# A change to a kernel

A Trainium2 kernel in raw Bass. Each change is traced through the code before it is run; then its result is given, and at the end why.

## The inputs

The reference program's inputs, by name, type and shape:

~~~text
L0_attn_x: float32 [4, 1024, 128]
L0_attn_Wq: float32 [128, 512]
L0_attn_Wkv: float32 [128, 1024]
L0_attn_Wout: float32 [512, 128]
L0_attn_lambda_q1: float32 [32]
L0_attn_lambda_k1: float32 [32]
L0_attn_lambda_q2: float32 [32]
L0_attn_lambda_k2: float32 [32]
L0_attn_gamma: float32 [64]
L0_ffn_sim_matrix: float32 [128, 16]
L0_ffn_gates: float32 [16]
L0_ffn_q_proj: float32 [16, 128, 64]
L0_ffn_k_proj: float32 [16, 128, 64]
L0_ffn_v_proj: float32 [16, 128, 64]
L0_ffn_o_proj: float32 [16, 64, 128]
~~~

## The kernel

This version passes the check below. Parts that the changes do not touch are left out, as marked.

~~~python
import math
from contextlib import ExitStack
import numpy as np
import concourse.bass as bass
from concourse import mybir
F32 = mybir.dt.float32
F16 = mybir.dt.float16
BF16 = mybir.dt.bfloat16
U32 = mybir.dt.uint32
ALU = mybir.AluOpType
ACT = mybir.ActivationFunctionType
AX = mybir.AxisListType
P = 128
B, T, C = 4, 1024, 128
NT = T // P
H, D = 8, 32
DV = 2 * D
G = H // 2
STEPS = B * G
UNITS = 16
ITERS = STEPS // 2
SLOTS = 2 * UNITS
HALF = T // 2
LAMBDA_INIT = 0.8 - 0.6 * math.exp(-0.3)
QSCALE = D ** -0.5
RMS_EPS = 1e-8
LN_EPS = 1e-5
TRANS_LAG = 3
SCALE_V = 768
DVE_COPIES = ()
RMS_AFTER = 4
PV_LAG = 11
PV_END = PV_LAG + NT - 1
COPY_LAG = PV_END
ROWS_LAG = COPY_LAG + 1
STAT_LAG = ROWS_LAG + 1
NORM_LAG = STAT_LAG + 3
COLS_LAG = NORM_LAG + 1
PROJECT_LAG = COLS_LAG + 1
TAIL_SLOTS = PROJECT_LAG + 3
PROJ_SLOTS = {4: ("v1", 0), 5: ("k0", 1), 7: ("k1", 1), 12: ("v0", 1), 13: ("q0", 2), 15: ("q1", 2)}
PARTS = ("q0", "q1", "k0", "k1", "v0", "v1")
AHEAD = [("q0", 0), ("q1", 0), ("k0", 0), ("k1", 0), ("v0", 0), ("q0", 1), ("q1", 1)]
E, DE = 16, 64
MASKED = -1e30
GATE_LEAST = 1e-12
PART2_LAG = 3
POOL_BATCHES, DVE_BATCHES = (0, 1), (2, 3)
LN_ORDER = (2, 0, 3, 1)
RSQ_SHIFT = 2.0 ** 30
RSQ_LEAST = 2.0 ** -64
def unit_of(s):
    j, u = divmod(s, UNITS)
    return j, j % 2, u // 8, (u // 4) % 2, u % 4, u % 8
def present(half, first, last):
    return not (first and half < 0) and not (last and half > 3)
def half_at(s, lag, first, last):
    half, rest = divmod(s - lag, 8)
    return half if rest == 0 and present(half, first, last) else None
def misc_fill(s, first, last):
    for stage, lag in (("rows", ROWS_LAG), ("cols", COLS_LAG), ("project", PROJECT_LAG)):
        if (s - lag) % 8 == 0:
            half = half_at(s, lag, first, last)
            return None if half is None else (stage, half)
    if s % UNITS not in PROJ_SLOTS or (first and s < 0):
        return None
    part, ahead = PROJ_SLOTS[s % UNITS]
    step = s // UNITS + ahead
    return None if last and step > 1 else (part, step)
def misc_fill_before(s, first, last):
    for r in range(s - 1, s - UNITS - 1, -1):
        if first and r < 0:
            return ("q1", 1)
        if found := misc_fill(r, first, last):
            return found
def block_kernel(nc, x, wq, wkv, wout, lq1, lk1, lq2, lk2, gamma, sim, gates, eq, ek, ev, eo, out):
    ctx = ExitStack()
    with ctx:
        stack_of = {"memory": ctx}
        def sb(name, shape, dt=F32):
            return stack_of["memory"].enter_context(nc.sbuf_tensor(name, shape, dt))
        def ps(name, shape, dt=F32):
            return stack_of["memory"].enter_context(nc.psum_tensor(name, shape, dt))
        def sem(name):
            return ctx.enter_context(nc.semaphore(name))
        resid = sb("resid", [P, B * NT, C])
        xnT = sb("xnT", [P, B * T])
        wo_sb = sb("wo_sb", [P, G, C])
        gcol = sb("gcol", [P, 1])
        ident = sb("ident", [P, P])
        lam_in = sb("lam_in", [P, 4, D])
        lam_pr = sb("lam_pr", [P, 2, D])
        lam = sb("lam", [P, 6])
        stat = sb("stat", [P, 8, NT])
        simn = sb("simn", [P, E])
        sgate = sb("sgate", [P, E])
        small = sb("small", [P, 8, E])
# ... lines 98 to 104 left out
        xg = sb("xg", [P, 2, T])
        wg = sb("wg", [P, 2, 3, P])
        split = sb("split", [P, 4, T], F16)
        qa = sb("qa", [P, 2, 4, T], F16)
        ka = sb("ka", [P, 2, 4, T], F16)
        v_sb = sb("v_sb", [P, 2, NT, P])
        prob1 = sb("prob1", [P, 4, T])
        prob2 = sb("prob2", [P, 2, T])
        probT = sb("probT", [P, 2, NT, 2, HALF])
# ... lines 114 to 121 left out
        attn_n = sb("attn_n", [P, 4, 2, DV])
        attn_nT = sb("attn_nT", [P, 4, P])
        tl = sb("tl", [P, 12, 8])
        xc = probT[:, 0, 0:2, :, :].rearrange("p a b c -> p (a b c)")[:, 0:T]
        xsq = probT[:, 0, 2:4, :, :].rearrange("p a b c -> p (a b c)")[:, 0:T]
        xn = probT[:, 0, 4:6, :, :].rearrange("p a b c -> p (a b c)")[:, 0:T]
        score_ps = ps("score_ps", [P, 2, T])
        trans_ps = ps("trans_ps", [P, 2, 512])
        attn_ps = ps("attn_ps", [P, HALF])
        misc_ps = ps("misc_ps", [P, 512])
        part1.close()
        stack_of["memory"] = ctx
        ew = sb("ew", [P, E, 3 * DE])
        eow = sb("eow", [P, E // 2, C])
# ... lines 136 to 162 left out
        qk_ps = ps("qk_ps", [P, 1024], F16)
        o2_ps = ps("o2_ps", [P, 512])
        y_ps = ps("y_ps", [P, 512])
        x_in, w_in, const_in = sem("x_in"), sem("w_in"), sem("const_in")
        ident_ok, lam_ok, wo_ok, lam_chain, lam_exp = (sem(n) for n in ("ident_ok", "lam_ok", "wo_ok", "lam_chain", "lam_exp"))
        ln_v, ln_sq, ln_y, ln_T, ln_evA, ln_evV = (sem(n) for n in ("ln_v", "ln_sq", "ln_y", "ln_T", "ln_evA", "ln_evV"))
        step_in = (sem("step_in_even"), sem("step_in_odd"))
        stacked = {"q": sem("q_stacked"), "k": sem("k_stacked")}
        filled = {part: sem("filled_" + part) for part in PARTS}
        high_ok = {"q": sem("q_high_ok"), "k": sem("k_high_ok")}
        low_ok = {"q": sem("q_low_ok"), "k": sem("k_low_ok")}
        v_ok, scaled_P, scaled_V = sem("v_ok"), sem("scaled_P"), sem("scaled_V")
        score_ok, max_ok, exp_ok, rec_ok, c_ok, mix_ok = (sem(n) for n in ("score_ok", "max_ok", "exp_ok", "rec_ok", "c_ok", "mix_ok"))
        trans_ok, pv_ok, attnT_ok = (sem(n) for n in ("trans_ok", "pv_ok", "attnT_ok"))
        probT_ok = (sem("probT_ok_0"), sem("probT_ok_1"))
# ... lines 178 to 189 left out
            "xs", "xT_ps", "xT_A", "xT_V", "qkv", "hi", "lo", "kv_read", "kv_first", "qkt_ps", "qkt", "s", "max", "exp",
            "pT_ps", "pT_A", "pT_V", "pv", "rec", "mx", "mT_ps", "mT_A", "mT_V", "y", "y_done"))
        stored = [sem("stored0"), sem("stored1")]
        LNV = 10
        C2V = 10
        GNORM, GEXP = 8, 20
        def gate_ps(n, half):
            return (t_ps[:, half, :], s2_ps[:, half * 512:(half + 1) * 512])[n % 2]
        def misc_free(eng, s, it, first, last):
            kind, which = misc_fill_before(s, first, last)
            if kind in PARTS:
                read(eng, kind, 2 * it + which)
            elif kind == "rows":
                eng.wait_ge(attn_copied, 2 * (4 * it + which + 1))
            elif kind == "cols":
                eng.wait_ge(attn_nT_ok, 4 * it + which + 1)
            else:
                eng.wait_ge(resid_ok, 4 * it + which + 1)
        def read(eng, part, j):
            eng.wait_ge(v_ok if part[0] == "v" else low_ok[part[0]], 2 * j + int(part[1]) + 1)
        def copied_by_dve(s):
            return s % 8 in DVE_COPIES
        def copy_probT(eng, copy, it, s, n, bank, first, last):
# ... lines 213 to 219 left out
            copy(probT[:, half % 2, 4 * bank:4 * bank + 4, u // 4, (u % 4) * P:(u % 4 + 1) * P],
                 trans_ps[:, bank, :].rearrange("p (k q) -> p k q", k=4)).then_inc(probT_ok[bank], 1)
        block = ctx.enter_context(nc.Block())
        @block.sync
        def _(sp):
            for b in range(B):
                sp.dma_start(resid[:, b * NT:(b + 1) * NT, :],
                             x[b].rearrange("(t p) c -> p t c", p=P)).then_inc(x_in, 16)
            for n, v in enumerate((lq1, lk1, lq2, lk2)):
                sp.dma_start(lam_in[:, n, :], v.rearrange("(a d) -> a d", a=1).to_broadcast([P, D])).then_inc(const_in, 16)
            sp.dma_start(gcol[0:DV, :], gamma.rearrange("(d a) -> d a", a=1)).then_inc(const_in, 16)
            sp.dma_start(gcol[DV:P, :], gamma.rearrange("(d a) -> d a", a=1)).then_inc(const_in, 16)
            sp.dma_start(wo_sb[:, :, :], wout.rearrange("(g p) c -> p g c", p=P)).then_inc(const_in, 16)
            sp.dma_start(simn[:, :], sim).then_inc(const2_in, 16)
            sp.dma_start(sgate[:, :], gates.rearrange("(a e) -> a e", a=1).to_broadcast([P, E])).then_inc(const2_in, 16)
            out_rows = out.rearrange("b (t p) c -> p (b t) c", p=P)
            def load_step(par, token0, column0):
                for n, w in enumerate((wq[:, bass.ds(column0, P)], wkv[:, bass.ds(column0, P)],
                                       wkv[:, bass.ds(column0 + H * DV, P)])):
                    sp.dma_start(wg[:, par, n, :], w).then_inc(step_in[par], 16)
                sp.dma_start(xg[:, par, :], xnT[:, bass.ds(token0, T)]).then_inc(step_in[par], 16)
            def stack(kind, par, j, scored=None):
                dst, base, order = {"q": (qa, 0, (0, 0, 1, 1)), "k": (ka, 2, (0, 1, 0, 1))}[kind]
                halves, tiles = 2 * (j + 1), None if scored is None else 2 * scored
                sp.wait_ge(low_ok[kind], halves)
                if scored is not None:
                    sp.wait_ge(score_ok, tiles)
                for row, part in enumerate(order):
                    for sub in range(4):
                        sp.dma_start(dst[D * row:D * row + D, par, sub, :],
                                     split[D * sub:D * sub + D, base + part, :]).then_inc(stacked[kind], 16)
            sp.wait_ge(ln_evA, B)
            sp.wait_ge(ln_evV, B)
            load_step(0, 0, 0)
            load_step(1, 0, P)
            stack("q", 0, 0)
            stack("k", 0, 0)
            stack("q", 1, 1)
            def two_steps(it, first, last):
                for k in range(2):
                    j = 2 * it + k
                    if not last:
                        token0, column0 = (j + 2) // G * T, (j + 2) % G * P
                        sp.wait_ge(filled["v1"], j + 1)
                        load_step(k, token0, column0)
                    if not (last and k == 1):
                        stack("k", (k + 1) % 2, j + 1, None if first and k == 0 else UNITS * j)
                    if not last:
                        stack("q", k, j + 2, UNITS * (j + 1))
            two_steps(0, True, False)
            with sp.Fori(1, ITERS - 1) as it:
                two_steps(it, False, False)
            two_steps(ITERS - 1, False, True)
            sp.wait_ge(resid_ok, 2 * STEPS)
            for n, w in enumerate((eq, ek, ev)):
                sp.dma_start(ew[:, :, n * DE:(n + 1) * DE], w.rearrange("e c d -> c e d")).then_inc(experts_in, 16)
            for half in range(2):
                sp.dma_start(eow[half * DE:(half + 1) * DE, :, :],
                             eo.rearrange("(g two) d c -> two d g c", two=2)[half]).then_inc(experts_in, 16)
            def store(tile, r):
                sp.wait_ge(y_done, tile + 1)
                sp.dma_start(out_rows[:, bass.ds(tile, 1), :], yo[:, r:r + 1, :]).then_inc(stored[r], 16)
# ... lines 282 to 287 left out
        def _(pool):
# ... lines 289 to 305 left out
            for i in (identb, identh):
                pool.affine_select(out=i[:, :], in_=i[:, :], compare_op=ALU.not_equal, fill=1.0, base=0,
                                   pattern=[[-1, P]], channel_multiplier=1).then_inc(mask_ok, 1)
            def mix(n, u):
                pool.wait_ge(c_ok, n + 1)
                pool.tensor_tensor(prob2[:, u % 2, SCALE_V:T], prob2[:, u % 2, SCALE_V:T],
                                   ccol[:, u % 2:u % 2 + 1].to_broadcast([P, T - SCALE_V]), ALU.mult).then_inc(scaled_P, 1)
                pool.wait_ge(scaled_P, n + 1)
                pool.wait_ge(scaled_V, n + 1)
                pool.tensor_tensor(prob1[:, u, :], prob1[:, u, :], prob2[:, u % 2, :], ALU.add).then_inc(mix_ok, 1)
            def rms(h):
                pool.wait_ge(stat_ok, 2 * (h + 1))
                pool.tensor_tensor(tl[:, 2, :], tl[:, 1, :], tl[:, 1, :], ALU.mult).then_inc(rms_v, 1)
                pool.wait_ge(rms_v, 4 * h + 1)
                pool.tensor_tensor(tl[:, 3, :], tl[:, 2, :], tl[:, 0, :], ALU.mult).then_inc(rms_v, 1)
                pool.wait_ge(rms_v, 4 * h + 2)
                pool.tensor_tensor(tl[:, 4, :], tl[:, 3, :], rms_const[:, 0:1].to_broadcast([P, 8]), ALU.pow).then_inc(rms_v, 1)
                pool.wait_ge(rms_v, 4 * h + 3)
                pool.tensor_tensor(tl[:, 5, :], tl[:, 4, :], rms_const[:, 1:2].to_broadcast([P, 8]), ALU.add).then_inc(rms_v, 1)
            def units(h, tail):
                for u in range(8):
                    mix(8 * h + u, u % 4)
                    if tail and u == RMS_AFTER:
                        rms(h - 2)
# ... lines 330 to 332 left out
                units(h, True)
            rms(2 * STEPS - 2)
            rms(2 * STEPS - 1)
            def tokens(ap):
                return ap.unsqueeze(2).to_broadcast([P, NT, C])
            pool.wait_ge(resid_ok, 2 * STEPS)
            pool.wait_ge(g_mean, 1)
            for b in POOL_BATCHES:
                pool.tensor_tensor(x2c[:, b * NT:(b + 1) * NT, :], resid[:, b * NT:(b + 1) * NT, :],
                                   tokens(gs[:, 1, b * NT:(b + 1) * NT]), ALU.add).then_inc(g_cP, 1)
            pool.wait_ge(g_cP, 2)
            pool.wait_ge(g_scale, 1)
# ... lines 345 to 361 left out
        @block.tensor
        def _(pe):
            pe.wait_ge(ident_ok, 2)
            def ln_transposes(b):
                pe.wait_ge(ln_v, LNV * (b + 1))
                if b > 0:
                    pe.wait_ge(ln_evA, b)
                    pe.wait_ge(ln_evV, b)
                for t in range(NT):
                    mm = pe.transpose(score_ps[:, 0, t * P:(t + 1) * P], xn[:, t * P:(t + 1) * P], ident[:, :])
                    if t % 4 == 3:
                        mm.then_inc(ln_T, 1)
            for b in range(B):
                ln_transposes(b)
            def proj_fill(part, j, par, pair):
                if part == "q0":
                    pe.wait_ge(step_in[par], 64 * (pair + 1))
                half = int(part[1])
                if part[0] != "v":
                    mm = pe.matmul(misc_ps[:, :], wg[:, par, "qk".index(part[0]), :],
                                   xg[:, par, half * HALF:(half + 1) * HALF], start=True, stop=True)
                else:
                    for t in range(4):
                        tile = half * 4 + t
                        mm = pe.matmul(misc_ps[:, t * P:(t + 1) * P], xg[:, par, tile * P:(tile + 1) * P],
                                       wg[:, par, 2, :], start=True, stop=True)
                mm.then_inc(filled[part], 1)
            before = None
            for part, j in AHEAD:
                if before:
                    read(pe, *before)
                proj_fill(part, j, j, 0)
                before = (part, j)
            def scores(n, s, sub, peeled):
                j, par, half, head, qt, _ = unit_of(s)
                if not (peeled and n < 1):
                    pe.wait_ge(exp_ok, 2 * n - 1 + sub)
                q0 = (half * 4 + qt) * P
                for kh in range(2):
                    mm = pe.matmul(score_ps[:, sub, kh * HALF:(kh + 1) * HALF],
                                   qa[:, par, head * 2 + sub, q0:q0 + P],
                                   ka[:, par, head * 2 + sub, kh * HALF:(kh + 1) * HALF], start=True, stop=True)
                mm.then_inc(score_ok, 1)
            def slots(it, first, last):
                end = SLOTS - 8 + TAIL_SLOTS if last else SLOTS
                if first:
                    pe.wait_ge(stacked["q"], 256)
                    pe.wait_ge(stacked["k"], 256)
                    scores(0, 0, 0, True)
                for s in range(end):
                    n = SLOTS * it + s
# ... lines 413 to 425 left out
                    def values(head):
                        return pe.matmul(attn_ps[head * DV:(head + 1) * DV, :],
                                         v_sb[:, (half // 2) % 2, kt, head * DV:(head + 1) * DV],
                                         probT[:, half % 2, kt, head, :], start=kt == 0, stop=kt == 7)
                    if present(half, first, last):
# ... lines 431 to 435 left out
                        if half % 2 == 0 and kt in (0, 4):
                            pe.wait_ge(v_ok, 2 * (2 * it + half // 2) + kt // 4 + 1)
                        values(0)
                    if s + 1 < SLOTS or not last:
                        if (s + 1) % UNITS == 0:
                            j = 2 * it + (s + 1) // UNITS
                            pe.wait_ge(stacked["q"], 256 * (j + 1))
                            pe.wait_ge(stacked["k"], 256 * (j + 1))
                        scores(n + 1, s + 1, 0, False)
                    if present(half, first, last):
                        values(1).then_inc(pv_ok, 1)
                    fill = misc_fill(s, first, last)
                    if fill:
                        misc_free(pe, s, it, first, last)
                        kind, which = fill
                        if kind in PARTS:
                            proj_fill(kind, 2 * it + which, which % 2, it + which // 2)
                        elif kind == "rows":
                            pe.wait_ge(attnT_ok, 4 * it + which + 1)
                            for t in range(4):
                                mm = pe.transpose(misc_ps[:, t * P:(t + 1) * P], attnT[:, t * P:(t + 1) * P], ident[:, :])
# ... lines 457 to 512 left out
                    def live(lag):
                        return not (first and t < lag) and not (last and t - lag >= NT)
# ... lines 515 to 632 left out
        def _(act):
            act.preload_act_table_set("natural_log_exp_and_others")
            def act_copy(dst, src):
                return act.activation(dst, src, ACT.Copy)
            act.wait_ge(lam_chain, 3)
            act.activation(lam[:, 2:4], lam[:, 0:2], ACT.Exp).then_inc(lam_exp, 1)
            for b in range(B):
                act.wait_ge(ln_v, LNV * b + 3)
                act.activation(xsq, xc, ACT.Square).then_inc(ln_sq, 1)
                act.wait_ge(ln_v, LNV * b + 5)
                act.activation(stat[:, 3, :], stat[:, 2, :], ACT.Ln).then_inc(ln_y, 1)
                act.wait_ge(ln_y, 2 * b + 1)
                act.activation(stat[:, 4, :], stat[:, 3, :], ACT.Exp, scale=-0.5).then_inc(ln_y, 1)
                act.wait_ge(ln_T, 2 * b + 1)
                act.activation(xnT[:, b * T:b * T + HALF], score_ps[:, 0, 0:HALF], ACT.Copy).then_inc(ln_evA, 1)
            def proj_copy(part, j, par, wait_old):
                act.wait_ge(filled[part], j + 1)
                kind, half = part[0], int(part[1])
                if kind != "v":
                    if half == 0 and wait_old:
                        act.wait_ge(stacked[kind], 256 * j)
                    act.activation(split[:, 2 * "qk".index(kind), half * HALF:(half + 1) * HALF], misc_ps[:, :],
                                   ACT.Copy, scale=QSCALE if kind == "q" else 1.0).then_inc(high_ok[kind], 1)
                else:
                    act.activation(v_sb[:, par, half * 4:(half + 1) * 4, :],
                                   misc_ps[:, :].rearrange("p (t d) -> p t d", t=4), ACT.Copy).then_inc(v_ok, 1)
            for part, j in AHEAD:
                proj_copy(part, j, j, j > 0)
            def slots(it, first, last):
                end = SLOTS - 8 + TAIL_SLOTS if last else SLOTS
                for s in range(end):
                    n = SLOTS * it + s
                    def softmax(sub):
                        act.wait_ge(max_ok, 2 * n + sub + 1)
                        if sub == 0 and not (first and s < 4):
                            act.wait_ge(trans_ok, 2 * (n - 3))
                        if sub == 1 and not (first and s < 2):
                            act.wait_ge(mix_ok, n - 1)
                        act.activation(prob2[:, s % 2, :] if sub else prob1[:, s % 4, :], score_ps[:, sub, :], ACT.Exp,
                                       bias=negmax[:, s % 2, sub:sub + 1],
                                       accum_out=sums[:, s // 8, sub, s % 8:s % 8 + 1]).then_inc(exp_ok, 1)
                    if s < SLOTS:
                        softmax(0)
                    copy_probT(act, act_copy, it, s, n, 0, first, last)
                    if s < SLOTS:
                        softmax(1)
                    if not copied_by_dve(s):
                        copy_probT(act, act_copy, it, s, n, 1, first, last)
                    half = half_at(s, COPY_LAG, first, last)
                    if half is not None:
                        act.wait_ge(pv_ok, 8 * (4 * it + half + 1))
                        if not (first and half == 0):
                            act.wait_ge(rows_ok, 4 * it + half)
                        act.activation(attnT[:, :], attn_ps[:, :], ACT.Copy).then_inc(attnT_ok, 1)
                    fill = misc_fill(s, first, last)
                    if fill and fill[0] in PARTS:
                        part, step = fill
                        proj_copy(part, 2 * it + step, step % 2, True)
                    elif fill and fill[0] == "rows":
                        act.wait_ge(rows_ok, 4 * it + fill[1] + 1)
                        act.activation(attn[:, :, :, :].rearrange("p t h d -> p (t h d)"), misc_ps[:, :],
                                       ACT.Copy).then_inc(attn_copied, 1)
                        act.activation(attn_sq[:, :, :, :].rearrange("p t h d -> p (t h d)"), misc_ps[:, :],
                                       ACT.Square, scale=DV ** -0.5).then_inc(attn_copied, 1)
                    elif fill and fill[0] == "cols":
                        act.wait_ge(cols_ok, 4 * it + fill[1] + 1)
                        act.activation(attn_nT[:, :, :].rearrange("p t q -> p (t q)"), misc_ps[:, :],
                                       ACT.Copy).then_inc(attn_nT_ok, 1)
# ... lines 701 to 733 left out
                    def live(lag):
                        return not (first and t < lag) and not (last and t - lag >= NT)
# ... lines 736 to 796 left out
        def _(dve):
# ... lines 798 to 808 left out
            def newton(y, v, t, u, sm, base):
                dve.tensor_tensor(t, v, y, ALU.mult).then_inc(sm, 1)
                dve.wait_ge(sm, base + 1)
                dve.tensor_tensor(u, t, y, ALU.mult).then_inc(sm, 1)
                dve.wait_ge(sm, base + 2)
                dve.tensor_scalar(u, u, -0.5, 1.5, ALU.mult, ALU.add).then_inc(sm, 1)
                dve.wait_ge(sm, base + 3)
            def tiles(ap):
                return ap.rearrange("p (t c) -> p t c", t=NT)
            for b in range(B):
                k = LNV * b
                dve.wait_ge(x_in, 16 * B)
                xb = resid[:, b * NT:(b + 1) * NT, :]
                dve.tensor_reduce(stat[:, 0, :], xb, AX.X, ALU.add).then_inc(ln_v, 1)
                dve.wait_ge(ln_v, k + 1)
                dve.tensor_scalar(stat[:, 1, :], stat[:, 0, :], -1.0 / C, None, ALU.mult).then_inc(ln_v, 1)
                dve.wait_ge(ln_v, k + 2)
                dve.tensor_tensor(tiles(xc), xb, stat[:, 1, :].unsqueeze(2).to_broadcast([P, NT, C]), ALU.add).then_inc(ln_v, 1)
                dve.wait_ge(ln_sq, b + 1)
                dve.tensor_reduce(stat[:, 0, :], tiles(xsq), AX.X, ALU.add).then_inc(ln_v, 1)
                dve.wait_ge(ln_v, k + 4)
                dve.tensor_scalar(stat[:, 2, :], stat[:, 0, :], 1.0 / C, LN_EPS, ALU.mult, ALU.add).then_inc(ln_v, 1)
                dve.wait_ge(ln_y, 2 * b + 2)
                newton(stat[:, 4, :], stat[:, 2, :], stat[:, 5, :], stat[:, 6, :], ln_v, k + 5)
                dve.tensor_tensor(stat[:, 7, :], stat[:, 4, :], stat[:, 6, :], ALU.mult).then_inc(ln_v, 1)
                dve.wait_ge(ln_v, k + 9)
                if b > 0:
                    dve.wait_ge(ln_T, 2 * b)
                dve.tensor_tensor(tiles(xn), tiles(xc), stat[:, 7, :].unsqueeze(2).to_broadcast([P, NT, C]), ALU.mult).then_inc(ln_v, 1)
                dve.wait_ge(ln_T, 2 * b + 2)
                dve.tensor_copy(xnT[:, b * T + HALF:(b + 1) * T], score_ps[:, 0, HALF:T]).then_inc(ln_evV, 1)
            def proj_low(part, j):
                kind, half = part[0], int(part[1])
                dve.wait_ge(high_ok[kind], 2 * j + half + 1)
                cols = slice(half * HALF, (half + 1) * HALF)
                row = 2 * "qk".index(kind)
                dve.scalar_tensor_tensor(out=split[:, row + 1, cols], in0=misc_ps[:, :],
                                         scalar=QSCALE if kind == "q" else 1.0, in1=split[:, row, cols],
                                         op0=ALU.mult, op1=ALU.subtract).then_inc(low_ok[kind], 1)
            for part, j in AHEAD:
                if part[0] != "v":
                    proj_low(part, j)
            def slots(it, first, last):
                end = SLOTS - 8 + TAIL_SLOTS if last else SLOTS
                for s in range(end):
# ... lines 854 to 879 left out
                        dve.tensor_tensor(tl[:, 7, :], tl[:, 6, :], tl[:, 1, :], ALU.mult).then_inc(norm_v, 1)
                    fill = None if first and s < 1 else misc_fill(s - 1, first, last)
                    if fill and fill[0] in PARTS and fill[0][0] != "v":
                        proj_low(fill[0], 2 * it + fill[1])
                    half = half_at(s, PROJECT_LAG + 1, first, last)
                    if half is not None:
                        step = 2 * it + half // 2
# ... lines 887 to 917 left out
            def link(ins, sm):
                links[sm.name] = links.get(sm.name, 0) + 1
                ins.then_inc(sm, 1)
                dve.wait_ge(sm, links[sm.name])
            def tokens(ap):
                return ap.unsqueeze(2).to_broadcast([P, NT, C])
            def rows(x, b):
                return x[:, b * NT:(b + 1) * NT, :]
            def per_tile(k, b):
                return gs[:, k, b * NT:(b + 1) * NT]
# ... lines 928 to 977 left out
            NTB = B * NT
            def per_token(ap):
                return ap.unsqueeze(2).to_broadcast([P, NTB, E])
            def per_expert(ap):
                return ap.unsqueeze(1).to_broadcast([P, NTB, E])
# ... lines 983 to 1015 left out
                    def live(lag):
                        return not (first and t < lag) and not (last and t - lag >= NT)
# ... lines 1018 to 1077 left out
_INS = ["L0_attn_x", "L0_attn_Wq", "L0_attn_Wkv", "L0_attn_Wout", "L0_attn_lambda_q1", "L0_attn_lambda_k1",
        "L0_attn_lambda_q2", "L0_attn_lambda_k2", "L0_attn_gamma", "L0_ffn_sim_matrix", "L0_ffn_gates",
        "L0_ffn_q_proj", "L0_ffn_k_proj", "L0_ffn_v_proj", "L0_ffn_o_proj"]
def kernel(**inputs):
# ... lines 1082 to 1085 left out
    for name in _INS:
        a = np.ascontiguousarray(inputs[name])
        arrays[f"in_{name}"] = a
        args.append(nc.dram_tensor(f"in_{name}", a.shape, mybir.dt.from_np(a.dtype), kind="ExternalInput").ap())
    out = nc.dram_tensor("out_0", (B, T, C), F32, kind="ExternalOutput").ap()
# ... lines 1091 to 1094 left out
~~~

## The check

Each version is built for the chip and then run in the instruction-level simulator with its race detector on. The run must end, and the outputs must be finite and agree with the reference within bounds. A version can fail by a data race, a semaphore race, a deadlock, NaN or inf, wrong values, a read of memory that it has not written, or a refusal by the build. The simulator fills memory that was never written with NaN and refuses most reads of bytes that still belong to an earlier tile. The race detector takes semaphore waits and drains, with what follows from them, as order. Queue order serves between TensorE's matmuls and transposes, except in the row-tile case below; on another engine it does not order a compute instruction's write after an earlier compute instruction's read, whatever the distance. It also counts as data races, when nothing orders them, two engines on one PSUM bank and 32-partition quadrant, reads included; two matmuls from different row tiles of one tiling mode into one bank and quadrant; and two Pool instructions in which different Q7 cores both read or both write the same 16 partitions, the cores being counted from each operand's start partition. A wait on an engine's compute instruction covers its earlier compute instructions. Most reads of SBUF or PSUM bytes last written under another tensor's name are refused, padding included.

## Change 1, to the kernel above

~~~diff
--- before.py
+++ after.py
@@ -40,7 +40,8 @@
 TAIL_SLOTS = PROJECT_LAG + 3
 PROJ_SLOTS = {4: ("v1", 0), 5: ("k0", 1), 7: ("k1", 1), 12: ("v0", 1), 13: ("q0", 2), 15: ("q1", 2)}
 PARTS = ("q0", "q1", "k0", "k1", "v0", "v1")
-AHEAD = [("q0", 0), ("q1", 0), ("k0", 0), ("k1", 0), ("v0", 0), ("q0", 1), ("q1", 1)]
+AHEAD = ("q0", "q1", "k0", "k1", "v0")
+FIRST_SLOTS = {1: ("q0", 1), 3: ("q1", 1), 8: ("ln", 0), 9: ("ln", 1), 10: ("ln", 2), 11: ("ln", 3), 14: ("ln", 4), 16: ("ln", 5)}
 E, DE = 16, 64
 MASKED = -1e30
 GATE_LEAST = 1e-12
@@ -58,6 +59,8 @@
     half, rest = divmod(s - lag, 8)
     return half if rest == 0 and present(half, first, last) else None
 def misc_fill(s, first, last):
+    if first and s in FIRST_SLOTS:
+        return FIRST_SLOTS[s]
     for stage, lag in (("rows", ROWS_LAG), ("cols", COLS_LAG), ("project", PROJECT_LAG)):
         if (s - lag) % 8 == 0:
             half = half_at(s, lag, first, last)
@@ -70,7 +73,7 @@
 def misc_fill_before(s, first, last):
     for r in range(s - 1, s - UNITS - 1, -1):
         if first and r < 0:
-            return ("q1", 1)
+            return (AHEAD[-1], 0)
         if found := misc_fill(r, first, last):
             return found
 def block_kernel(nc, x, wq, wkv, wout, lq1, lk1, lq2, lk2, gamma, sim, gates, eq, ek, ev, eo, out):
@@ -91,7 +94,7 @@
         lam_in = sb("lam_in", [P, 4, D])
         lam_pr = sb("lam_pr", [P, 2, D])
         lam = sb("lam", [P, 6])
-        stat = sb("stat", [P, 8, NT])
+        stat = sb("stat", [P, 8, B * NT])
         simn = sb("simn", [P, E])
         sgate = sb("sgate", [P, E])
         small = sb("small", [P, 8, E])
@@ -122,13 +125,15 @@
         attn_n = sb("attn_n", [P, 4, 2, DV])
         attn_nT = sb("attn_nT", [P, 4, P])
         tl = sb("tl", [P, 12, 8])
-        xc = probT[:, 0, 0:2, :, :].rearrange("p a b c -> p (a b c)")[:, 0:T]
-        xsq = probT[:, 0, 2:4, :, :].rearrange("p a b c -> p (a b c)")[:, 0:T]
-        xn = probT[:, 0, 4:6, :, :].rearrange("p a b c -> p (a b c)")[:, 0:T]
+        xc_all = probT[:, 0, :, :, :].rearrange("p a b c -> p (a b c)")[:, 0:B * T]
+        xn_all = probT[:, 1, :, :, :].rearrange("p a b c -> p (a b c)")[:, 0:B * T]
+        xc, xn, xsq = ([f(b) for b in range(B)] for f in (
+            lambda b: xc_all[:, b * T:(b + 1) * T], lambda b: xn_all[:, b * T:(b + 1) * T], lambda b: prob1[:, b, :]))
         score_ps = ps("score_ps", [P, 2, T])
         trans_ps = ps("trans_ps", [P, 2, 512])
         attn_ps = ps("attn_ps", [P, HALF])
         misc_ps = ps("misc_ps", [P, 512])
+        ahead_ps = [score_ps[:, n // 2, n % 2 * HALF:(n % 2 + 1) * HALF] for n in range(4)] + [misc_ps[:, :]]
         part1.close()
         stack_of["memory"] = ctx
         ew = sb("ew", [P, E, 3 * DE])
@@ -163,9 +168,11 @@
         qk_ps = ps("qk_ps", [P, 1024], F16)
         o2_ps = ps("o2_ps", [P, 512])
         y_ps = ps("y_ps", [P, 512])
-        x_in, w_in, const_in = sem("x_in"), sem("w_in"), sem("const_in")
+        x_in, const_in = [sem(f"x_in{b}") for b in range(B)], sem("const_in")
         ident_ok, lam_ok, wo_ok, lam_chain, lam_exp = (sem(n) for n in ("ident_ok", "lam_ok", "wo_ok", "lam_chain", "lam_exp"))
-        ln_v, ln_sq, ln_y, ln_T, ln_evA, ln_evV = (sem(n) for n in ("ln_v", "ln_sq", "ln_y", "ln_T", "ln_evA", "ln_evV"))
+        ln_v, ln_sq, ln_y, ln_T, ln_A, ln_V, ln_late = (sem(n) for n in ("ln_v", "ln_sq", "ln_y", "ln_T", "ln_A", "ln_V", "ln_late"))
+        ln_mean_v, ln_mean, ln_centred, ln_scale, ln_normed = (sem(n) for n in ("ln_mean_v", "ln_mean", "ln_centred", "ln_scale", "ln_normed"))
+        first_weights, first_stacked = sem("first_weights"), sem("first_stacked")
         step_in = (sem("step_in_even"), sem("step_in_odd"))
         stacked = {"q": sem("q_stacked"), "k": sem("k_stacked")}
         filled = {part: sem("filled_" + part) for part in PARTS}
@@ -190,7 +197,7 @@
             "xs", "xT_ps", "xT_A", "xT_V", "qkv", "hi", "lo", "kv_read", "kv_first", "qkt_ps", "qkt", "s", "max", "exp",
             "pT_ps", "pT_A", "pT_V", "pv", "rec", "mx", "mT_ps", "mT_A", "mT_V", "y", "y_done"))
         stored = [sem("stored0"), sem("stored1")]
-        LNV = 10
+        LNV = 18
         C2V = 10
         GNORM, GEXP = 8, 20
         def gate_ps(n, half):
@@ -199,6 +206,8 @@
             kind, which = misc_fill_before(s, first, last)
             if kind in PARTS:
                 read(eng, kind, 2 * it + which)
+            elif kind == "ln":
+                eng.wait_ge(ln_late, which + 1)
             elif kind == "rows":
                 eng.wait_ge(attn_copied, 2 * (4 * it + which + 1))
             elif kind == "cols":
@@ -222,9 +231,16 @@
         block = ctx.enter_context(nc.Block())
         @block.sync
         def _(sp):
+            def weights(par, column0, done):
+                for n, w in enumerate((wq[:, bass.ds(column0, P)], wkv[:, bass.ds(column0, P)],
+                                       wkv[:, bass.ds(column0 + H * DV, P)])):
+                    sp.dma_start(wg[:, par, n, :], w).then_inc(done, 16)
             for b in range(B):
                 sp.dma_start(resid[:, b * NT:(b + 1) * NT, :],
-                             x[b].rearrange("(t p) c -> p t c", p=P)).then_inc(x_in, 16)
+                             x[b].rearrange("(t p) c -> p t c", p=P)).then_inc(x_in[b], 16)
+                if b == 0:
+                    weights(0, 0, first_weights)
+            weights(1, P, first_weights)
             for n, v in enumerate((lq1, lk1, lq2, lk2)):
                 sp.dma_start(lam_in[:, n, :], v.rearrange("(a d) -> a d", a=1).to_broadcast([P, D])).then_inc(const_in, 16)
             sp.dma_start(gcol[0:DV, :], gamma.rearrange("(d a) -> d a", a=1)).then_inc(const_in, 16)
@@ -234,26 +250,27 @@
             sp.dma_start(sgate[:, :], gates.rearrange("(a e) -> a e", a=1).to_broadcast([P, E])).then_inc(const2_in, 16)
             out_rows = out.rearrange("b (t p) c -> p (b t) c", p=P)
             def load_step(par, token0, column0):
-                for n, w in enumerate((wq[:, bass.ds(column0, P)], wkv[:, bass.ds(column0, P)],
-                                       wkv[:, bass.ds(column0 + H * DV, P)])):
-                    sp.dma_start(wg[:, par, n, :], w).then_inc(step_in[par], 16)
+                weights(par, column0, step_in[par])
                 sp.dma_start(xg[:, par, :], xnT[:, bass.ds(token0, T)]).then_inc(step_in[par], 16)
+            def stack_rows(kind, par, subs, done):
+                dst, base, order = {"q": (qa, 0, (0, 0, 1, 1)), "k": (ka, 2, (0, 1, 0, 1))}[kind]
+                for sub in subs:
+                    for row, part in enumerate(order):
+                        sp.dma_start(dst[D * row:D * row + D, par, sub, :],
+                                     split[D * sub:D * sub + D, base + part, :]).then_inc(done, 16)
             def stack(kind, par, j, scored=None):
-                dst, base, order = {"q": (qa, 0, (0, 0, 1, 1)), "k": (ka, 2, (0, 1, 0, 1))}[kind]
                 halves, tiles = 2 * (j + 1), None if scored is None else 2 * scored
                 sp.wait_ge(low_ok[kind], halves)
                 if scored is not None:
                     sp.wait_ge(score_ok, tiles)
-                for row, part in enumerate(order):
-                    for sub in range(4):
-                        sp.dma_start(dst[D * row:D * row + D, par, sub, :],
-                                     split[D * sub:D * sub + D, base + part, :]).then_inc(stacked[kind], 16)
-            sp.wait_ge(ln_evA, B)
-            sp.wait_ge(ln_evV, B)
-            load_step(0, 0, 0)
-            load_step(1, 0, P)
-            stack("q", 0, 0)
-            stack("k", 0, 0)
+                stack_rows(kind, par, range(4), stacked[kind])
+            for kind in "qk":
+                sp.wait_ge(low_ok[kind], 2)
+                stack_rows(kind, 0, (0, 1), first_stacked)
+            for kind in "qk":
+                stack_rows(kind, 0, (2, 3), stacked[kind])
+            for par in range(2):
+                sp.dma_start(xg[:, par, :], xnT[:, 0:T]).then_inc(step_in[par], 16)
             stack("q", 1, 1)
             def two_steps(it, first, last):
                 for k in range(2):
@@ -267,6 +284,7 @@
                     if not last:
                         stack("q", k, j + 2, UNITS * (j + 1))
             two_steps(0, True, False)
+            sp.wait_ge(ln_late, 6)
             with sp.Fori(1, ITERS - 1) as it:
                 two_steps(it, False, False)
             two_steps(ITERS - 1, False, True)
@@ -306,6 +324,19 @@
             for i in (identb, identh):
                 pool.affine_select(out=i[:, :], in_=i[:, :], compare_op=ALU.not_equal, fill=1.0, base=0,
                                    pattern=[[-1, P]], channel_multiplier=1).then_inc(mask_ok, 1)
+            def tokens(ap):
+                return ap.unsqueeze(2).to_broadcast([P, NT, C])
+            def tiles(ap):
+                return ap.rearrange("p (t c) -> p t c", t=NT)
+            pool.wait_ge(ln_mean, 1)
+            for b in range(1, B):
+                pool.tensor_tensor(tiles(xc[b]), resid[:, b * NT:(b + 1) * NT, :],
+                                   tokens(stat[:, 1, b * NT:(b + 1) * NT]), ALU.add).then_inc(ln_centred, 1)
+            pool.wait_ge(ln_centred, B - 1)
+            pool.wait_ge(ln_scale, 1)
+            for b in range(1, B):
+                pool.tensor_tensor(tiles(xn[b]), tiles(xc[b]), tokens(stat[:, 7, b * NT:(b + 1) * NT]),
+                                   ALU.mult).then_inc(ln_normed, 1)
             def mix(n, u):
                 pool.wait_ge(c_ok, n + 1)
                 pool.tensor_tensor(prob2[:, u % 2, SCALE_V:T], prob2[:, u % 2, SCALE_V:T],
@@ -333,8 +364,6 @@
                 units(h, True)
             rms(2 * STEPS - 2)
             rms(2 * STEPS - 1)
-            def tokens(ap):
-                return ap.unsqueeze(2).to_broadcast([P, NT, C])
             pool.wait_ge(resid_ok, 2 * STEPS)
             pool.wait_ge(g_mean, 1)
             for b in POOL_BATCHES:
@@ -362,36 +391,27 @@
         @block.tensor
         def _(pe):
             pe.wait_ge(ident_ok, 2)
-            def ln_transposes(b):
-                pe.wait_ge(ln_v, LNV * (b + 1))
-                if b > 0:
-                    pe.wait_ge(ln_evA, b)
-                    pe.wait_ge(ln_evV, b)
-                for t in range(NT):
-                    mm = pe.transpose(score_ps[:, 0, t * P:(t + 1) * P], xn[:, t * P:(t + 1) * P], ident[:, :])
-                    if t % 4 == 3:
-                        mm.then_inc(ln_T, 1)
-            for b in range(B):
-                ln_transposes(b)
-            def proj_fill(part, j, par, pair):
-                if part == "q0":
-                    pe.wait_ge(step_in[par], 64 * (pair + 1))
+            pe.wait_ge(ln_v, 10)
+            for t in range(NT):
+                mm = pe.transpose(trans_ps[:, t // 4, t % 4 * P:(t % 4 + 1) * P], xn[0][:, t * P:(t + 1) * P], ident[:, :])
+                if t % 4 == 3:
+                    mm.then_inc(ln_T, 1)
+            def proj_fill(part, into, x, par):
                 half = int(part[1])
                 if part[0] != "v":
-                    mm = pe.matmul(misc_ps[:, :], wg[:, par, "qk".index(part[0]), :],
-                                   xg[:, par, half * HALF:(half + 1) * HALF], start=True, stop=True)
+                    mm = pe.matmul(into, wg[:, par, "qk".index(part[0]), :],
+                                   x[:, half * HALF:(half + 1) * HALF], start=True, stop=True)
                 else:
                     for t in range(4):
                         tile = half * 4 + t
-                        mm = pe.matmul(misc_ps[:, t * P:(t + 1) * P], xg[:, par, tile * P:(tile + 1) * P],
+                        mm = pe.matmul(into[:, t * P:(t + 1) * P], x[:, tile * P:(tile + 1) * P],
                                        wg[:, par, 2, :], start=True, stop=True)
                 mm.then_inc(filled[part], 1)
-            before = None
-            for part, j in AHEAD:
-                if before:
-                    read(pe, *before)
-                proj_fill(part, j, j, 0)
-                before = (part, j)
+            pe.wait_ge(first_weights, 96)
+            pe.wait_ge(ln_A, 1)
+            pe.wait_ge(ln_V, 1)
+            for n, part in enumerate(AHEAD):
+                proj_fill(part, ahead_ps[n], xnT[:, 0:T], 0)
             def scores(n, s, sub, peeled):
                 j, par, half, head, qt, _ = unit_of(s)
                 if not (peeled and n < 1):
@@ -405,8 +425,7 @@
             def slots(it, first, last):
                 end = SLOTS - 8 + TAIL_SLOTS if last else SLOTS
                 if first:
-                    pe.wait_ge(stacked["q"], 256)
-                    pe.wait_ge(stacked["k"], 256)
+                    pe.wait_ge(first_stacked, 256)
                     scores(0, 0, 0, True)
                 for s in range(end):
                     n = SLOTS * it + s
@@ -437,10 +456,10 @@
                             pe.wait_ge(v_ok, 2 * (2 * it + half // 2) + kt // 4 + 1)
                         values(0)
                     if s + 1 < SLOTS or not last:
-                        if (s + 1) % UNITS == 0:
+                        if (s + 1) % UNITS == 0 or (first and s + 1 == 4):
                             j = 2 * it + (s + 1) // UNITS
-                            pe.wait_ge(stacked["q"], 256 * (j + 1))
-                            pe.wait_ge(stacked["k"], 256 * (j + 1))
+                            pe.wait_ge(stacked["q"], 256 * j + 128)
+                            pe.wait_ge(stacked["k"], 256 * j + 128)
                         scores(n + 1, s + 1, 0, False)
                     if present(half, first, last):
                         values(1).then_inc(pv_ok, 1)
@@ -449,7 +468,15 @@
                         misc_free(pe, s, it, first, last)
                         kind, which = fill
                         if kind in PARTS:
-                            proj_fill(kind, 2 * it + which, which % 2, it + which // 2)
+                            pe.wait_ge(step_in[which % 2], 64 * (it + which // 2) + 16)
+                            proj_fill(kind, misc_ps[:, :], xg[:, which % 2, :], which % 2)
+                        elif kind == "ln":
+                            b = 1 + which // 2
+                            pe.wait_ge(ln_normed, b)
+                            for t in range(4):
+                                c0 = (which % 2 * 4 + t) * P
+                                mm = pe.transpose(misc_ps[:, t * P:(t + 1) * P], xn[b][:, c0:c0 + P], ident[:, :])
+                            mm.then_inc(ln_T, 1)
                         elif kind == "rows":
                             pe.wait_ge(attnT_ok, 4 * it + which + 1)
                             for t in range(4):
@@ -636,28 +663,36 @@
                 return act.activation(dst, src, ACT.Copy)
             act.wait_ge(lam_chain, 3)
             act.activation(lam[:, 2:4], lam[:, 0:2], ACT.Exp).then_inc(lam_exp, 1)
-            for b in range(B):
-                act.wait_ge(ln_v, LNV * b + 3)
-                act.activation(xsq, xc, ACT.Square).then_inc(ln_sq, 1)
-                act.wait_ge(ln_v, LNV * b + 5)
-                act.activation(stat[:, 3, :], stat[:, 2, :], ACT.Ln).then_inc(ln_y, 1)
-                act.wait_ge(ln_y, 2 * b + 1)
-                act.activation(stat[:, 4, :], stat[:, 3, :], ACT.Exp, scale=-0.5).then_inc(ln_y, 1)
-                act.wait_ge(ln_T, 2 * b + 1)
-                act.activation(xnT[:, b * T:b * T + HALF], score_ps[:, 0, 0:HALF], ACT.Copy).then_inc(ln_evA, 1)
-            def proj_copy(part, j, par, wait_old):
+            act.wait_ge(ln_v, 3)
+            act.activation(xsq[0], xc[0], ACT.Square).then_inc(ln_sq, 1)
+            act.wait_ge(ln_v, 5)
+            act.activation(stat[:, 3, 0:NT], stat[:, 2, 0:NT], ACT.Ln).then_inc(ln_y, 1)
+            act.wait_ge(ln_y, 1)
+            act.activation(stat[:, 4, 0:NT], stat[:, 3, 0:NT], ACT.Exp, scale=-0.5).then_inc(ln_y, 1)
+            act.wait_ge(ln_T, 1)
+            act.activation(xnT[:, 0:HALF], trans_ps[:, 0, :], ACT.Copy).then_inc(ln_A, 1)
+            def proj_copy(part, j, par, wait_old, src):
                 act.wait_ge(filled[part], j + 1)
                 kind, half = part[0], int(part[1])
                 if kind != "v":
                     if half == 0 and wait_old:
-                        act.wait_ge(stacked[kind], 256 * j)
-                    act.activation(split[:, 2 * "qk".index(kind), half * HALF:(half + 1) * HALF], misc_ps[:, :],
+                        act.wait_ge(stacked[kind], 256 * j - 128)
+                    if half == 0 and wait_old == "first":
+                        act.wait_ge(first_stacked, 256)
+                    act.activation(split[:, 2 * "qk".index(kind), half * HALF:(half + 1) * HALF], src,
                                    ACT.Copy, scale=QSCALE if kind == "q" else 1.0).then_inc(high_ok[kind], 1)
                 else:
                     act.activation(v_sb[:, par, half * 4:(half + 1) * 4, :],
-                                   misc_ps[:, :].rearrange("p (t d) -> p t d", t=4), ACT.Copy).then_inc(v_ok, 1)
-            for part, j in AHEAD:
-                proj_copy(part, j, j, j > 0)
+                                   src.rearrange("p (t d) -> p t d", t=4), ACT.Copy).then_inc(v_ok, 1)
+            for n, part in enumerate(AHEAD):
+                proj_copy(part, 0, 0, None, ahead_ps[n])
+            for b in range(1, B):
+                act.wait_ge(ln_centred, b)
+                act.activation(xsq[b], xc[b], ACT.Square).then_inc(ln_sq, 1)
+            act.wait_ge(ln_v, LNV - 4)
+            act.activation(stat[:, 3, NT:], stat[:, 2, NT:], ACT.Ln).then_inc(ln_y, 1)
+            act.wait_ge(ln_y, 3)
+            act.activation(stat[:, 4, NT:], stat[:, 3, NT:], ACT.Exp, scale=-0.5).then_inc(ln_y, 1)
             def slots(it, first, last):
                 end = SLOTS - 8 + TAIL_SLOTS if last else SLOTS
                 for s in range(end):
@@ -687,7 +722,11 @@
                     fill = misc_fill(s, first, last)
                     if fill and fill[0] in PARTS:
                         part, step = fill
-                        proj_copy(part, 2 * it + step, step % 2, True)
+                        proj_copy(part, 2 * it + step, step % 2, "first" if first and step == 1 else "later", misc_ps[:, :])
+                    elif fill and fill[0] == "ln":
+                        act.wait_ge(ln_T, 2 + fill[1] + 1)
+                        act.activation(xnT[:, T + fill[1] * HALF:T + (fill[1] + 1) * HALF], misc_ps[:, :],
+                                       ACT.Copy).then_inc(ln_late, 1)
                     elif fill and fill[0] == "rows":
                         act.wait_ge(rows_ok, 4 * it + fill[1] + 1)
                         act.activation(attn[:, :, :, :].rearrange("p t h d -> p (t h d)"), misc_ps[:, :],
@@ -815,39 +854,51 @@
                 dve.wait_ge(sm, base + 3)
             def tiles(ap):
                 return ap.rearrange("p (t c) -> p t c", t=NT)
-            for b in range(B):
-                k = LNV * b
-                dve.wait_ge(x_in, 16 * B)
-                xb = resid[:, b * NT:(b + 1) * NT, :]
-                dve.tensor_reduce(stat[:, 0, :], xb, AX.X, ALU.add).then_inc(ln_v, 1)
-                dve.wait_ge(ln_v, k + 1)
-                dve.tensor_scalar(stat[:, 1, :], stat[:, 0, :], -1.0 / C, None, ALU.mult).then_inc(ln_v, 1)
-                dve.wait_ge(ln_v, k + 2)
-                dve.tensor_tensor(tiles(xc), xb, stat[:, 1, :].unsqueeze(2).to_broadcast([P, NT, C]), ALU.add).then_inc(ln_v, 1)
-                dve.wait_ge(ln_sq, b + 1)
-                dve.tensor_reduce(stat[:, 0, :], tiles(xsq), AX.X, ALU.add).then_inc(ln_v, 1)
-                dve.wait_ge(ln_v, k + 4)
-                dve.tensor_scalar(stat[:, 2, :], stat[:, 0, :], 1.0 / C, LN_EPS, ALU.mult, ALU.add).then_inc(ln_v, 1)
-                dve.wait_ge(ln_y, 2 * b + 2)
-                newton(stat[:, 4, :], stat[:, 2, :], stat[:, 5, :], stat[:, 6, :], ln_v, k + 5)
-                dve.tensor_tensor(stat[:, 7, :], stat[:, 4, :], stat[:, 6, :], ALU.mult).then_inc(ln_v, 1)
-                dve.wait_ge(ln_v, k + 9)
-                if b > 0:
-                    dve.wait_ge(ln_T, 2 * b)
-                dve.tensor_tensor(tiles(xn), tiles(xc), stat[:, 7, :].unsqueeze(2).to_broadcast([P, NT, C]), ALU.mult).then_inc(ln_v, 1)
-                dve.wait_ge(ln_T, 2 * b + 2)
-                dve.tensor_copy(xnT[:, b * T + HALF:(b + 1) * T], score_ps[:, 0, HALF:T]).then_inc(ln_evV, 1)
-            def proj_low(part, j):
+            def tokens(ap):
+                return ap.unsqueeze(2).to_broadcast([P, NT, C])
+            def batch_sums(b):
+                dve.wait_ge(x_in[b], 16)
+                return dve.tensor_reduce(stat[:, 0, b * NT:(b + 1) * NT], resid[:, b * NT:(b + 1) * NT, :], AX.X, ALU.add)
+            batch_sums(0).then_inc(ln_v, 1)
+            dve.wait_ge(ln_v, 1)
+            dve.tensor_scalar(stat[:, 1, 0:NT], stat[:, 0, 0:NT], -1.0 / C, None, ALU.mult).then_inc(ln_v, 1)
+            dve.wait_ge(ln_v, 2)
+            dve.tensor_tensor(tiles(xc[0]), resid[:, 0:NT, :], tokens(stat[:, 1, 0:NT]), ALU.add).then_inc(ln_v, 1)
+            batch_sums(1).then_inc(ln_mean_v, 1)
+            dve.wait_ge(ln_sq, 1)
+            dve.tensor_reduce(stat[:, 0, 0:NT], tiles(xsq[0]), AX.X, ALU.add).then_inc(ln_v, 1)
+            dve.wait_ge(ln_v, 4)
+            dve.tensor_scalar(stat[:, 2, 0:NT], stat[:, 0, 0:NT], 1.0 / C, LN_EPS, ALU.mult, ALU.add).then_inc(ln_v, 1)
+            dve.wait_ge(ln_y, 2)
+            newton(stat[:, 4, 0:NT], stat[:, 2, 0:NT], stat[:, 5, 0:NT], stat[:, 6, 0:NT], ln_v, 5)
+            dve.tensor_tensor(stat[:, 7, 0:NT], stat[:, 4, 0:NT], stat[:, 6, 0:NT], ALU.mult).then_inc(ln_v, 1)
+            dve.wait_ge(ln_v, 9)
+            dve.tensor_tensor(tiles(xn[0]), tiles(xc[0]), tokens(stat[:, 7, 0:NT]), ALU.mult).then_inc(ln_v, 1)
+            batch_sums(2).then_inc(ln_mean_v, 1)
+            dve.wait_ge(ln_T, 2)
+            dve.tensor_copy(xnT[:, HALF:T], trans_ps[:, 1, :]).then_inc(ln_V, 1)
+            batch_sums(3).then_inc(ln_mean_v, 1)
+            dve.wait_ge(ln_mean_v, B - 1)
+            dve.tensor_scalar(stat[:, 1, NT:], stat[:, 0, NT:], -1.0 / C, None, ALU.mult).then_inc(ln_mean, 1)
+            def proj_low(part, j, src):
                 kind, half = part[0], int(part[1])
                 dve.wait_ge(high_ok[kind], 2 * j + half + 1)
                 cols = slice(half * HALF, (half + 1) * HALF)
                 row = 2 * "qk".index(kind)
-                dve.scalar_tensor_tensor(out=split[:, row + 1, cols], in0=misc_ps[:, :],
+                dve.scalar_tensor_tensor(out=split[:, row + 1, cols], in0=src,
                                          scalar=QSCALE if kind == "q" else 1.0, in1=split[:, row, cols],
                                          op0=ALU.mult, op1=ALU.subtract).then_inc(low_ok[kind], 1)
-            for part, j in AHEAD:
+            for n, part in enumerate(AHEAD):
                 if part[0] != "v":
-                    proj_low(part, j)
+                    proj_low(part, 0, ahead_ps[n])
+            for b in range(1, B):
+                dve.wait_ge(ln_sq, b + 1)
+                dve.tensor_reduce(stat[:, 0, b * NT:(b + 1) * NT], tiles(xsq[b]), AX.X, ALU.add).then_inc(ln_v, 1)
+            dve.wait_ge(ln_v, 13)
+            dve.tensor_scalar(stat[:, 2, NT:], stat[:, 0, NT:], 1.0 / C, LN_EPS, ALU.mult, ALU.add).then_inc(ln_v, 1)
+            dve.wait_ge(ln_y, 4)
+            newton(stat[:, 4, NT:], stat[:, 2, NT:], stat[:, 5, NT:], stat[:, 6, NT:], ln_v, 14)
+            dve.tensor_tensor(stat[:, 7, NT:], stat[:, 4, NT:], stat[:, 6, NT:], ALU.mult).then_inc(ln_scale, 1)
             def slots(it, first, last):
                 end = SLOTS - 8 + TAIL_SLOTS if last else SLOTS
                 for s in range(end):
@@ -880,7 +931,7 @@
                         dve.tensor_tensor(tl[:, 7, :], tl[:, 6, :], tl[:, 1, :], ALU.mult).then_inc(norm_v, 1)
                     fill = None if first and s < 1 else misc_fill(s - 1, first, last)
                     if fill and fill[0] in PARTS and fill[0][0] != "v":
-                        proj_low(fill[0], 2 * it + fill[1])
+                        proj_low(fill[0], 2 * it + fill[1], misc_ps[:, :])
                     half = half_at(s, PROJECT_LAG + 1, first, last)
                     if half is not None:
                         step = 2 * it + half // 2
@@ -919,8 +970,6 @@
                 links[sm.name] = links.get(sm.name, 0) + 1
                 ins.then_inc(sm, 1)
                 dve.wait_ge(sm, links[sm.name])
-            def tokens(ap):
-                return ap.unsqueeze(2).to_broadcast([P, NT, C])
             def rows(x, b):
                 return x[:, b * NT:(b + 1) * NT, :]
             def per_tile(k, b):
~~~

### Trace

**Step 1. Hunks in order.**
- `AHEAD` shrinks to five parts of step 0. `FIRST_SLOTS` puts q0/q1 of step 1 in slots 1 and 3, and six "ln" fills in slots 8, 9, 10, 11, 14, 16. `misc_fill` and `misc_fill_before` follow.
- `stat` grows to B*NT columns (768 bytes more per partition).
- `xc` moves to `probT[:, 0]`, `xn` to `probT[:, 1]`, four batches each, and `xsq` to `prob1`. `ahead_ps` names four score banks and misc.
- Semaphores: `x_in[b]`, `ln_A`, `ln_V`, `ln_late`, `ln_mean*`, `ln_centred`, `ln_scale`, `ln_normed`, `first_weights`, `first_stacked`.
- SP: early weights, a split first stack, xg loads, `ln_late` wait before the loop.
- Pool: centres and normalises batches 1 to 3.
- PE: batch 0 transposed through `trans_ps`, projections straight from `xnT`, late transposes as misc fills.
- ACT and DVE: batch 0 first, the others later; proj functions take a source.

**Step 2. Startup counts.** DVE's `ln_v` for batch 0: sum 1, mean 2, centre 3, square sum 4, variance 5, newton 6 to 8, scale 9, xn 10. PE waits 10. The late part gives 11, 12, 13 for three sums, 14 for variance, and newton with base 14 gives 15 to 17. ACT waits `LNV - 4` = 14, as required. `ln_y` runs 1, 2, then 3, 4, matching its waits. The loop Pool → ACT squares → DVE sums → ACT Ln/Exp → DVE `ln_scale` → Pool has no backward wait.

**Step 3. Is `stat[:, 0, NT:]` overwritten while the mean still reads it?** The second sums wait `ln_sq` b+1. That ACT square waited `ln_centred`, and Pool waited `ln_mean`, which the mean operation increments. The chain orders the write.

**Step 4. First projections in PSUM.** q0 and q1 use score banks 0 and 1, k0 and k1 use 2 and 3, v0 uses misc. DVE reads each score bank after ACT's `high_ok`, so ACT and DVE do not share one bank at once. `scores(0, 0, 0, True)` waits `first_stacked` 256 (2 kinds × 2 subs × 4 rows × 16). SP issued those after `low_ok` 2 of both kinds, so all four banks have been read. Misc at slot 1: slots back to r = 0 give none, then `(AHEAD[-1], 0)` waits v_ok 1. Closed.

**Step 5. DMA counts.** Each kind's first stack puts 128 on `stacked`, and later ones add 256. PE waits 128 before head 1 (s+1 = 4), then 256*j+128. The first slot overwrite of `split` waits `256*1 - 128` = 128 and `first_stacked` 256. `step_in` starts with 16 from xg; step 1 waits 16, step 2 waits 80. `first_weights` reaches 6 × 16 = 96. The first `two_steps` loads only token 0 (steps 2 and 3), and `ln_late` 6 stands before step 4 is loaded. These agree.

**Step 6. `prob1` as xsq.** The first exp into `prob1` waits `max_ok`, an increment of DVE after its late reduces in program order; a wait on it covers them. `probT[:, 0]` as xc: the copy of unit 0 needs its transposes, thus the mix, thus Pool instructions after its `ln_normed` multiplies. Closed, given the mix wait among the omitted transposes.

**Step 7. `probT[:, 1]` as xn: when is it overwritten?** `probT` is [P, 2, 8, 2, 512]. One kt index holds 2 × 512 = 1024 floats = T, so `xn[b]` is exactly `probT[:, 1, b, :, :]`, kt 0 to 3. `copy_probT` writes `probT[:, half % 2, 4 * bank:4 * bank + 4, u // 4, (u % 4) * P:...]`; bank 0 therefore covers kt 0 to 3, all four xn batches. Its index lines are partly left out, but `TRANS_LAG = 3` and `PV_LAG = 11` place unit s-3 in slot s: half 1 is copied in slots 11 to 18. Softmax's `trans_ok` wait of `2 * (n - 3)` agrees with that lag.

Bank 0 writes inside `xn[3]`: slot 11 columns 0:128, slot 12 128:256, slot 13 256:384, slot 14 384:512, slot 15 512:640, slot 16 640:768.

**Step 8. When is xn read?** Fill (ln, w) reads batch `1 + which // 2`. Slots 8 and 9 read xn[1], before slot 11. Slot 10 reads xn[2] 0:512, and ACT's slot 10 `ln_T` wait precedes its slot 11 copy: ordered. Slot 11 reads xn[2] 512:1024, while the slot 11 copy touches 0:128: disjoint; its own ln wait precedes the head 1 copies of slot 15. Slot 14 reads xn[3] 0:512 and slot 16 reads xn[3] 512:1024. Both overlap writes of step 7.

**Step 9. Could PE run slot 14's fill before the copies?** `misc_free` at s = 14 finds slot 13's ("q0", 2) and waits `low_ok["q"]` 5. That needs ACT's slot 13 `proj_copy`, behind its copies of slots 11 to 13. Thus columns 0:384 of xn[3] already hold probabilities: those token tiles of xnT become wrong for batch 3.

**Step 10. Is slot 14's own copy ordered against the read?** ACT's copy into columns 384:512 needs only trans_ok for unit 11 (`DVE_COPIES = ()`, so ACT makes it). PE's fill has waited `low_ok` from slot 13 and, for the next scores, `exp_ok` 2n+1, which is `softmax(0)` of slot 14. ACT places the copy after that softmax. ACT's wait `ln_T` 7 comes later, in the fill part of slot 14. Nothing printed orders this write and the PE read of the same bytes. A trans_ps reuse wait at slot 14 would cover slot 13's copy only. Slot 16 repeats this with columns 640:768. The placement of the transposes within PE's slot is left out; if they preceded the fill, as the copy order suggests, the read and write are a race.

**Step 11. Remaining places.** Pool's new operands are SBUF only. Its instructions use all 128 partitions from partition 0, so cores keep their own partitions. ln fills collide with no rows, cols or project stage: those begin at 19, 24 and 25. `ln_late` rises in fill order.

**Step 12. Weighing.** The fault is the lifetime of `xn[3]` in `probT[:, 1]`. The race of slot 14 between ACT's probability copy and PE's transpose should be reported while running. The ordered overwrite of the first three tiles would give wrong values even without it, but a final comparison comes later. The forecast is a data race, with wrong values second.

Verdict before the run: it fails with a data race (chance of passing: 4 in 100).

### Result

The version failed with a data race.

~~~text
RaceCondition: Single-core race (core 0)
READ(probT) without proper synchronization with prior op WRITE(probT) which is Activation instruction #78, but this READ is only synchronized with Activation instructions through #77.
Prior Instruction I-5905 : ACT Activation wait:S[trans_ok]>=23 out=[dt.float32@probT_set+8576:[[16384, 128], [1024, 4], [1, 128]]] in=[dt.float32@trans_ps_set:[[1024, 128], [1, 512]], 0, 1, 0] func=ActivationFunctionType.Copy  update:S[probT_ok_0]++1
Current Instruction I-1000 :  PE Matmult out=[dt.float32@misc_ps_set+384:[[512, 128], [1, 128]]] in=[dt.float32@ident_set:[[128, 128], [1, 128]], dt.float32@probT_set+11648:[[16384, 128], [1, 128]]] start_tensor_calc=True stop_tensor_calc=True is_transpose=True tile_size=(128, 128) tile_position=(0, 0)  update:S[ln_T]++1
~~~

## Trying a fix

Step 10 found this. The write at `probT_set+8576` (`trans_ok` 23) is its slot 14 copy; the PE read at 11648 is the fourth tile of `xn[3]`. Both late batch 3 fills must come earlier: that also cures step 9's ordered overwrite, which a wait alone would leave.

~~~diff
--- before.py
+++ after.py
@@ -42,5 +42,5 @@
 PARTS = ("q0", "q1", "k0", "k1", "v0", "v1")
 AHEAD = ("q0", "q1", "k0", "k1", "v0")
-FIRST_SLOTS = {1: ("q0", 1), 3: ("q1", 1), 8: ("ln", 0), 9: ("ln", 1), 10: ("ln", 2), 11: ("ln", 3), 14: ("ln", 4), 16: ("ln", 5)}
+FIRST_SLOTS = {1: ("q0", 1), 2: ("ln", 0), 3: ("q1", 1), 6: ("ln", 1), 8: ("ln", 2), 9: ("ln", 3), 10: ("ln", 4), 11: ("ln", 5)}
 E, DE = 16, 64
 MASKED = -1e30
~~~

Fill 4 now ends before ACT's slot 10 `ln_T` wait of 7, ahead of the slot 11 copy; fill 5 reads columns 512:1024, first overwritten in slot 15. Slots 2 and 6 were free and `ln_late` still rises in order. PE now waits for `ln_normed` in slot 2, but that chain needs no PE slot, so no deadlock is expected. A fault beyond slot 14 could still have been hidden. Chance of passing: 88 in 100.

The patched version passed the check.

The run confirms that the patched version passes the check; it was not run on a chip. The patch cures the fault and keeps all six deferred fills, but gives up slack: PE wants `ln_normed` 1 in slot 2 instead of slot 8. "Both late batch 3 fills must come earlier" is too strong, since a buffer outside `probT` for `xn[3]` would also serve. The slot of each copy rests on left-out lines.

## Why change 1 failed

The rule is the checker's: only waits and drains order two engines. Before the change all transposes of the first LayerNorm preceded the slots. A chip would be harmed. The Trainium skill's overview says engines run in parallel and synchronise only through semaphores. Moreover columns 0:384 of `xn[3]` were overwritten before the read on every schedule.

The trace in hindsight. Steps 7 to 10 decided it, with the same slot, copy and column range as the message. Step 4 has one false statement: "SP issued those after `low_ok` 2 of both kinds". The q copies wait only for `low_ok["q"]`; the k copies wait for `low_ok["k"]` too. The full 256 needs both, so its conclusion stands. Steps 7 and 10 rested on left-out lines for the slot of each copy and the place of the PE transposes; the message's offset and `trans_ok` value confirm the copy's unit and columns. The wrong values of step 9 were not shown by a run; the patched version lacks them, since batch 3 is transposed in slots 10 and 11, before its bytes are overwritten. Slot 16's race was not reported either, and the patch moves that fill to slot 11.

To carry over. When prologue work on borrowed scratch is deferred into a pipeline's slots, compute for each deferred read the slot in which the buffer's real owner first writes those same offsets, and find a wait that puts the read before that write. A wait that orders them the other way, as for columns 0:384 here, gives wrong data without a race.
